# A change to a kernel

A Trainium2 kernel in Tile for eight cores. Each change is traced through the code before it is run; then its result is given, and at the end why.

## The inputs

From the reference program:

~~~python
kernel_name = 'mk_vit_tower_cls_d1_tok_img2048_r4_cd61d4'
~~~

The reference program's inputs, by name, type and shape, before any split over the cores:

~~~text
x: bfloat16 [16, 256, 64, 2]
cls_tok: bfloat16 [1, 1, 512]
L0_tok_log_dt: bfloat16 [256]
L0_tok_B_ri: bfloat16 [256, 64, 2]
L0_tok_inv_A_real: bfloat16 [256, 64]
L0_tok_A_imag: bfloat16 [256, 64]
L0_attn_gamma: bfloat16 [512]
L0_attn_beta: bfloat16 [512]
L0_attn_W_in: bfloat16 [512, 384]
L0_attn_b_in: bfloat16 [384]
L0_attn_W_out: bfloat16 [128, 512]
L0_attn_b_out: bfloat16 [512]
L0_attn_W_skip: bfloat16 [512, 512]
L0_attn_b_skip: bfloat16 [512]
L0_ffn_gate_w: bfloat16 [512, 8]
L0_ffn_w_gate: bfloat16 [8, 512, 352]
L0_ffn_w_up: bfloat16 [8, 512, 352]
L0_ffn_w_down: bfloat16 [8, 352, 512]
L0_ffn_sw_gate: bfloat16 [512, 704]
L0_ffn_sw_up: bfloat16 [512, 704]
L0_ffn_sw_down: bfloat16 [704, 512]
~~~

## The kernel

This version passes the check below. Parts that the changes do not touch are left out, as marked.

~~~python
from concourse import mybir, bass
from concourse.masks import make_identity
F32 = mybir.dt.float32
BF16 = mybir.dt.bfloat16
U32 = mybir.dt.uint32
I32 = mybir.dt.int32
ALU = mybir.AluOpType
ACTF = mybir.ActivationFunctionType
AX = mybir.AxisListType
_R = ("core_a", "core_b", "hbm")
def input_shard_spec():
    return {
        "x": (None, _R, None, None),
        "L0_tok_log_dt": (_R,),
        "L0_tok_B_ri": (_R, None, None),
        "L0_tok_inv_A_real": (_R, None),
        "L0_tok_A_imag": (_R, None),
    }
def kernel(tc, ins, outs):
    nc = tc.nc
    V, S, G, T = nc.vector, nc.scalar, nc.gpsimd, nc.tensor
    out = outs[0]
    pid_v = nc.vector.partition_id()
    pid_s = nc.sync.partition_id()
    import contextlib
    es = contextlib.ExitStack()
    with es:
        cp = es.enter_context(tc.sbuf_pool(name="const", bufs=1))
# ... lines 29 to 36 left out
        def ps(shape, dt=F32):
            return pm.tile(shape, dt, name="pm", tag="pm")
        def acc(shape, dt=F32):
            return pgu.tile(shape, dt, name="pgu", tag="pgu")
        def psy(shape, dt=F32):
            return py_.tile(shape, dt, name="py", tag="py")
        par = tp.tile([16, 4, 2, 64], BF16, name="par")
        br = tp.tile([16, 2, 64, 2], BF16, name="br")
        ldt = tp.tile([16, 2], BF16, name="ldt")
# ... lines 46 to 50 left out
        xt = tp.tile([128, 4, 128], BF16, name="xt")
        nc.sync.dma_start(out=xt[:], in_=ins["x"].rearrange("c h n r -> (c h) (n r)").rearrange("(i p) f -> p i f", p=128))
        vec = cp.tile([23, 128], BF16, name="vec")
# ... lines 54 to 57 left out
        b12 = cp.tile([2, 512], BF16, name="b12")
        nc.sync.dma_start(out=b12[0:1], in_=ins["L0_attn_b_out"][:].unsqueeze(0))
        nc.sync.dma_start(out=b12[1:2], in_=ins["L0_attn_b_skip"][:].unsqueeze(0))
        ident = cp.tile([128, 128], BF16, name="ident")
        make_identity(nc, ident[:])
        mhalf = cp.tile([128, 8], F32, name="mhalf")
        G.memset(mhalf[:], -0.5)
        junk = cp.tile([128, 1], F32, name="junk")
        S.activation(junk[:], mhalf[:, 0:1], ACTF.Exp)
        win = ap.tile([128, 4, 384], BF16, name="win")
        nc.sync.dma_start(out=win[:], in_=ins["L0_attn_W_in"].rearrange("(k p) s -> p k s", p=128))
        wskip = ap.tile([128, 4, 512], BF16, name="wskip")
        nc.sync.dma_start(out=wskip[:], in_=ins["L0_attn_W_skip"].rearrange("(k p) s -> p k s", p=128))
        wout = ap.tile([128, 512], BF16, name="wout")
        nc.sync.dma_start(out=wout[:], in_=ins["L0_attn_W_out"][:, :])
        gw = cp.tile([128, 4, 8], BF16, name="gw")
        nc.sync.dma_start(out=gw[:], in_=ins["L0_ffn_gate_w"].rearrange("(k p) s -> p k s", p=128))
        cwg = ap.tile([128, 4, 352], BF16, name="cwg")
        cwu = ap.tile([128, 4, 352], BF16, name="cwu")
        cwd = ap.tile([128, 3, 512], BF16, name="cwd")
        csg = ap.tile([128, 4, 88], BF16, name="csg")
        csu = ap.tile([128, 4, 88], BF16, name="csu")
        csd = ap.tile([88, 512], BF16, name="csd")
        G.memset(cwd[0:32, 2], 0.0)
        dyn = lambda name: ins[name][bass.ds(pid_s, 1)]
        nc.sync.dma_start(out=cwg[:], in_=dyn("L0_ffn_w_gate").rearrange("e (k p) s -> p (e k) s", p=128))
        nc.sync.dma_start(out=cwu[:], in_=dyn("L0_ffn_w_up").rearrange("e (k p) s -> p (e k) s", p=128))
        nc.sync.dma_start(out=cwd[:, 0:2], in_=ins["L0_ffn_w_down"][bass.ds(pid_s, 1), 0:256].rearrange("e (k p) s -> p (e k) s", p=128))
        nc.sync.dma_start(out=cwd[32:128, 2], in_=ins["L0_ffn_w_down"][bass.ds(pid_s, 1), 256:352].rearrange("e p s -> p (e s)"))
        nc.sync.dma_start(out=csg[:], in_=ins["L0_ffn_sw_gate"][:, bass.ds(pid_s * 88, 88)].rearrange("(k p) s -> p k s", p=128))
        nc.sync.dma_start(out=csu[:], in_=ins["L0_ffn_sw_up"][:, bass.ds(pid_s * 88, 88)].rearrange("(k p) s -> p k s", p=128))
        nc.sync.dma_start(out=csd[:], in_=ins["L0_ffn_sw_down"][bass.ds(pid_s * 88, 88), :])
        swg = cp.tile([128, 4, 704], BF16, name="swg")
        nc.sync.dma_start(out=swg[:], in_=ins["L0_ffn_sw_gate"].rearrange("(k p) s -> p k s", p=128))
        swu = cp.tile([128, 4, 704], BF16, name="swu")
        nc.sync.dma_start(out=swu[:], in_=ins["L0_ffn_sw_up"].rearrange("(k p) s -> p k s", p=128))
        wg = cp.tile([128, 8, 4, 352], BF16, name="wg")
        wu = cp.tile([128, 8, 4, 352], BF16, name="wu")
        wd = cp.tile([128, 8, 3, 512], BF16, name="wd")
        swd = cp.tile([128, 6, 512], BF16, name="swd")
        for e in range(8):
            nc.sync.dma_start(out=wg[:, e], in_=ins["L0_ffn_w_gate"][e].rearrange("(k p) s -> p k s", p=128))
            nc.sync.dma_start(out=wu[:, e], in_=ins["L0_ffn_w_up"][e].rearrange("(k p) s -> p k s", p=128))
            nc.sync.dma_start(out=wd[:, e, 0:2], in_=ins["L0_ffn_w_down"][e, 0:256].rearrange("(k p) s -> p k s", p=128))
            nc.sync.dma_start(out=wd[32:128, e, 2], in_=ins["L0_ffn_w_down"][e, 256:352])
        nc.sync.dma_start(out=swd[:, 0:5], in_=ins["L0_ffn_sw_down"][0:640, :].rearrange("(k p) s -> p k s", p=128))
        nc.sync.dma_start(out=swd[64:128, 5], in_=ins["L0_ffn_sw_down"][640:704, :])
        pP = ps([128, 5, 16], BF16)
        for k in range(2):
            T.transpose(pP[:, k], par[:, k].rearrange("g a n -> g (a n)"), ident[0:16, 0:16])
        V.tensor_copy(par[:, 2], br[:, :, :, 0])
        V.tensor_copy(par[:, 3], br[:, :, :, 1])
        ldtb = tp.tile([16, 2, 64], BF16, name="ldtb")
        S.copy(ldtb[:], ldt[:].unsqueeze(2).to_broadcast([16, 2, 64]))
        T.transpose(pP[:, 4], ldtb[:].rearrange("g a n -> g (a n)"), ident[0:16, 0:16])
        for k in range(2, 4):
            T.transpose(pP[:, k], par[:, k].rearrange("g a n -> g (a n)"), ident[0:16, 0:16])
        sm = tp.tile([128, 24, 16], F32, name="sm")
        AR, DT, AI, BR, BI, ZR, ZI, U1, ZI2, U2, DEN, Q, GR, GI, A1, A2, B1, B2, ZQ = range(19)
        f = lambda k: sm[:, k]
        S.activation(f(DT), pP[:, 4], ACTF.Exp)
        S.activation(f(AR), pP[:, 0], ACTF.Exp)
        V.tensor_copy(f(AI), pP[:, 1])
        S.copy(sm[:, BR:BI + 1], pP[:, 2:4])
        S.activation(junk[:], f(AR)[:, 0:1], ACTF.Silu)
        V.scalar_tensor_tensor(f(ZR), f(AR), -0.5, f(DT), ALU.mult, ALU.mult)
        V.scalar_tensor_tensor(f(ZI), f(AI), 0.5, f(DT), ALU.mult, ALU.mult)
# ... lines 125 to 132 left out
        va = tp.tile([128, 2, 17, 16], F32, name="va")
# ... lines 134 to 137 left out
        def cmul(eng, o, a, b_re, b_im, J, tag):
            t1 = tp.tile([128, 2, J, 16], F32, name="cm1" + tag, tag="cm1" + tag, bufs=2)
            t2 = tp.tile([128, 2, J, 16], F32, name="cm2" + tag, tag="cm2" + tag, bufs=2)
            bb = lambda z: z.unsqueeze(1).unsqueeze(1).to_broadcast([128, 2, J, 16])
            eng.tensor_tensor(t1[:], a, bb(b_re), ALU.mult)
            eng.tensor_tensor(t2[:], a, bb(b_im), ALU.mult)
            eng.tensor_tensor(o[:, 0], t1[:, 0], t2[:, 1], ALU.subtract)
            eng.tensor_tensor(o[:, 1], t1[:, 1], t2[:, 0], ALU.add)
        for k in (1, 2, 4, 8):
            cmul(V, va[:, :, k + 1:2 * k + 1], va[:, :, 1:k + 1], va[:, 0, k], va[:, 1, k], k, "v")
        vab = tp.tile([128, 2, 16, 16], BF16, name="vab")
        V.tensor_copy(vab[:], va[:, :, 0:16])
        vb = tp.tile([128, 2, 9, 16], F32, name="vb")
# ... lines 151 to 154 left out
        vbb = tp.tile([128, 2, 8, 16], BF16, name="vbb")
# ... lines 156 to 163 left out
        v0 = tp.tile([128, 2, 4, 16], F32, name="v0")
# ... lines 165 to 169 left out
        v0b = tp.tile([128, 3, 4, 16], BF16, name="v0b")
# ... lines 171 to 178 left out
        ct = tp.tile([128, 2, 16, 16], BF16, name="ct")
# ... lines 180 to 183 left out
        v1 = [tp.tile([128, 2, 8, 16, 8], BF16, name=f"v1{gh}") for gh in range(2)]
        wc = [tp.tile([128, 4, 2, 16, 8], BF16, name=f"wc{gh}") for gh in range(2)]
        hT = ap.tile([128, 4, 16, 32], BF16, name="hT")
        pks = {}
        fl = lambda z: z.rearrange("p a i g -> p (a i) g")
        def gen_w(gh):
            gs = slice(8 * gh, 8 * gh + 8)
            w1 = tp.tile([128, 4, 2, 16, 8], BF16, name="w1", tag="w1")
            w2 = tp.tile([128, 4, 2, 16, 8], BF16, name="w2", tag="w2")
            cb = fl(ct[:, :, :, gs]).unsqueeze(1).to_broadcast([128, 4, 32, 8])
            vv = lambda q: v0b[:, q, :, gs].unsqueeze(2).to_broadcast([128, 4, 32, 8])
            V.tensor_tensor(w1[:].rearrange("p l a c g -> p l (a c) g"), cb, vv(0), ALU.mult)
            V.tensor_tensor(w2[:].rearrange("p l a c g -> p l (a c) g"), cb, vv(2), ALU.mult)
            V.tensor_tensor(wc[gh][:, :, 0], w1[:, :, 0], w2[:, :, 1], ALU.add)
            V.tensor_tensor(wc[gh][:, :, 1], w2[:, :, 0], w1[:, :, 1], ALU.subtract)
        def gen_v(gh):
            gs = slice(8 * gh, 8 * gh + 8)
            for jh in range(2):
                js = slice(4 * jh, 4 * jh + 4)
                t1 = tp.tile([128, 4, 2, 16, 8], BF16, name="vt1", tag="vt1", bufs=2)
                t2 = tp.tile([128, 4, 2, 16, 8], BF16, name="vt2", tag="vt2", bufs=2)
                va_ = fl(vab[:, :, :, gs]).unsqueeze(1).to_broadcast([128, 4, 32, 8])
                vv = lambda q: vbb[:, q, js, gs].unsqueeze(2).to_broadcast([128, 4, 32, 8])
                V.tensor_tensor(t1[:].rearrange("p l a c g -> p l (a c) g"), va_, vv(0), ALU.mult)
                V.tensor_tensor(t2[:].rearrange("p l a c g -> p l (a c) g"), va_, vv(1), ALU.mult)
                V.tensor_tensor(v1[gh][:, 0, js], t1[:, :, 0], t2[:, :, 1], ALU.subtract)
                V.tensor_tensor(v1[gh][:, 1, js], t1[:, :, 1], t2[:, :, 0], ALU.add)
        def k_mm(gh):
            for a in range(2):
                pk = acc([128, 8, 4, 16])
                pa_ = slice(64 * a, 64 * a + 64)
                for g in range(8):
                    for pl in range(2):
                        T.matmul(pk[:, g], lhsT=v1[gh][pa_, pl, :, :, g],
                                 rhs=wc[gh][pa_, :, pl, :, g],
                                 start=(pl == 0), stop=(pl == 1))
                h0 = a * 16 + gh * 8
                for l in range(4):
                    eng = V.tensor_copy if l % 2 == 0 and gh == 1 else S.copy
                    eng(hT[:, l, :, h0:h0 + 8].rearrange("p c g -> p g c"), pk[:, :, l])
        gen_v(0)
        gen_v(1)
# ... lines 226 to 228 left out
        k_mm(1)
        pv = ps([128, 24], BF16)
        T.transpose(pv[:, 0:23], vec[:], ident[0:23, 0:23])
        vcol = cp.tile([128, 23], F32, name="vcol")
        S.copy(vcol[:], pv[:, 0:23])
        betab = cp.tile([128, 4], BF16, name="betab")
        S.copy(betab[:], pv[:, 4:8])
        pbi = ps([128, 3])
        for j in range(3):
            for k in range(4):
                T.matmul(pbi[:, j:j + 1], lhsT=win[:, k, 128 * j:128 * j + 128], rhs=betab[:, k:k + 1], start=(k == 0), stop=(k == 3))
        binc = cp.tile([128, 3], F32, name="binc")
        S.copy(binc[:], pbi[:])
        G.tensor_tensor(binc[:], binc[:], vcol[:, 8:11], ALU.add)
        hb0 = cp.tile([128, 1], F32, name="hb0")
# ... lines 244 to 247 left out
        ones = cp.tile([128, 128], BF16, name="ones")
        G.memset(ones[:], 1.0)
        mean = cp.tile([128, 128], F32, name="mean")
        G.memset(mean[:], 1.0 / 512)
        onef = cp.tile([128, 128], F32, name="onef")
        G.memset(onef[:], 1.0)
        iota8 = cp.tile([128, 8], F32, name="iota8")
        G.iota(iota8[:], [[1, 8]], base=0, channel_multiplier=0, allow_small_or_imprecise_dtypes=True)
        EPS = 1e-5
        def small(shape, dt=F32):
            small.n += 1
            return ap.tile(shape, dt, name=f"cl{small.n}")
        small.n = 0
        def allsum(x, w):
            p = ps([128, 1])
            j4, t = small([128, 4]), small([128, 1])
            S.activation(j4[:], x, ACTF.Copy, accum_out=t[:])
            T.matmul(p[:], lhsT=w[:], rhs=t[:], start=True, stop=True)
            r = small([128, 1])
            S.copy(r[:], p[:])
            return r
        def center(x):
            m = allsum(x, mean)
            d = small([128, 4])
            G.tensor_scalar(d[:], x, m[:, 0:1], None, ALU.subtract)
            d2 = small([128, 4])
            G.tensor_tensor(d2[:], d[:], d[:], ALU.mult)
            return d, allsum(d2[:], mean)
# ... lines 276 to 299 left out
        def top2(lg, nt, pool, tag):
            mx = pool.tile([128, nt, 8], F32, name="mx" + tag, tag="mx" + tag)
            ix = pool.tile([128, nt, 8], U32, name="ix" + tag, tag="ix" + tag)
            for j in range(nt):
                V.max(mx[:, j], lg[:, j])
                V.max_index(ix[:, j], mx[:, j], lg[:, j])
            ixf = pool.tile([128, nt, 2], F32, name="ixf" + tag, tag="ixf" + tag)
            V.tensor_copy(ixf[:], ix[:, :, 0:2])
            m12 = pool.tile([128, nt, 2, 8], BF16, name="m12" + tag, tag="m12" + tag)
            V.tensor_tensor(m12[:], iota8[:].unsqueeze(1).unsqueeze(1).to_broadcast([128, nt, 2, 8]), ixf[:].unsqueeze(3).to_broadcast([128, nt, 2, 8]), ALU.is_equal)
            return m12, mx
        def weights(eng, lg, mx, m12, nt, pool, tag, out_):
            dl = pool.tile([128, nt, 9], F32, name="dl" + tag, tag="dl" + tag)
            tt = pool.tile([128, nt, 9], F32, name="tt" + tag, tag="tt" + tag)
            ex = pool.tile([128, nt, 9], F32, name="ex" + tag, tag="ex" + tag)
            sm_ = pool.tile([128, nt], F32, name="sm" + tag, tag="sm" + tag)
            cm = pool.tile([128, nt, 8], F32, name="cm" + tag, tag="cm" + tag)
            eng.tensor_tensor(dl[:, :, 0:8], lg, mx[:, :, 0:1].to_broadcast([128, nt, 8]), ALU.subtract)
            eng.tensor_tensor(dl[:, :, 8], mx[:, :, 1], mx[:, :, 0], ALU.subtract)
            S.activation(tt[:], dl[:], ACTF.Tanh, scale=0.5)
            eng.tensor_scalar(ex[:], tt[:], -1.0, 1.0, ALU.mult, ALU.add)
            V.reciprocal(ex[:], ex[:])
            eng.tensor_scalar(tt[:], tt[:], 1.0, None, ALU.add)
            eng.tensor_tensor(ex[:], tt[:], ex[:], ALU.mult)
            V.tensor_reduce(sm_[:], ex[:, :, 0:8], AX.X, ALU.add)
            V.reciprocal(sm_[:], sm_[:])
            eng.tensor_tensor(cm[:], ex[:, :, 8:9].to_broadcast([128, nt, 8]), m12[:, :, 1], ALU.mult)
            eng.tensor_tensor(cm[:], cm[:], m12[:, :, 0], ALU.add)
            eng.tensor_tensor(out_, cm[:], sm_[:].unsqueeze(2).to_broadcast([128, nt, 8]), ALU.mult)
        CH = (0, 128, 224)
        SCH = (0, 128, 256, 384, 512, 576)
        mine = [ap.tile([128, 16], F32, name=f"mine{a}") for a in range(2)]
        every = [ap.tile([128, 8, 16], F32, name=f"every{a}") for a in range(2)]
        def cls_ffn():
            pyc = ps([128, 4])
            for o in range(4):
                for k in range(4):
                    T.matmul(pyc[:, o:o + 1], lhsT=wskip[:, k, 128 * o:128 * o + 128], rhs=x1c[:, k:k + 1], start=(k == 0), stop=False)
                T.matmul(pyc[:, o:o + 1], lhsT=wout[:, 128 * o:128 * o + 128], rhs=yc[:], start=False, stop=True)
            h1c = small([128, 4])
            S.copy(h1c[:], pyc[:])
            for r0 in (11, 15, 19):
                G.tensor_tensor(h1c[:], h1c[:], vcol[:, r0:r0 + 4], ALU.add)
            d, v = center(h1c[:])
            G.tensor_scalar(v[:], v[:], EPS, None, ALU.add)
            G.tensor_tensor(v[:], v[:], mhalf[:, 0:1], ALU.pow)
            xnc = small([128, 4], BF16)
            G.tensor_scalar(xnc[:], d[:], v[:, 0:1], None, ALU.mult)
            gx = small([128, 4, 8])
            G.tensor_tensor(gx[:], gw[:], xnc[:].unsqueeze(2).to_broadcast([128, 4, 8]), ALU.mult)
            plc = ps([128, 8])
            for k in range(4):
                T.matmul(plc[:], lhsT=onef[:], rhs=gx[:, k], start=(k == 0), stop=(k == 3))
            lgc = small([128, 8])
            S.copy(lgc[:], plc[:])
            m12c, mxc = top2(lgc[:].unsqueeze(1), 1, ap, "c")
            cbc = small([128, 1, 8])
            weights(G, lgc[:].unsqueeze(1), mxc, m12c, 1, ap, "c", cbc[:])
            wcl = small([128, 1])
            V.tensor_copy(wcl[:], cbc[:, 0, bass.ds(pid_v, 1)])
            pc1, pc2 = ps([128, 4]), ps([128, 4])
            for hc in range(4):
                for p_, we, ws in ((pc1, cwg, csg), (pc2, cwu, csu)):
                    for k in range(4):
                        if hc < 3:
                            T.matmul(p_[:, hc:hc + 1], lhsT=we[:, k, CH[hc]:CH[hc] + 128], rhs=xnc[:, k:k + 1], start=(k == 0), stop=(k == 3))
                        else:
                            T.matmul(p_[0:88, 3:4], lhsT=ws[:, k], rhs=xnc[:, k:k + 1], start=(k == 0), stop=(k == 3))
            sc, uc = small([128, 4]), small([128, 4])
            S.activation(sc[:, 0:3], pc1[:, 0:3], ACTF.Silu)
            S.activation(sc[0:88, 3:4], pc1[0:88, 3:4], ACTF.Silu)
            S.copy(uc[:, 0:3], pc2[:, 0:3])
            S.copy(uc[0:88, 3:4], pc2[0:88, 3:4])
            gcl = small([128, 4], BF16)
            G.tensor_tensor(sc[:, 0:3], sc[:, 0:3], wcl[:].to_broadcast([128, 3]), ALU.mult)
            G.tensor_tensor(gcl[:, 0:3], sc[:, 0:3], uc[:, 0:3], ALU.mult)
            G.tensor_tensor(gcl[0:88, 3:4], sc[0:88, 3:4], uc[0:88, 3:4], ALU.mult)
            pdc = ps([128, 4])
            for o in range(4):
                for hc in range(3):
                    T.matmul(pdc[:, o:o + 1], lhsT=cwd[:, hc, 128 * o:128 * o + 128], rhs=gcl[:, hc:hc + 1], start=(hc == 0), stop=False)
                T.matmul(pdc[:, o:o + 1], lhsT=csd[:, 128 * o:128 * o + 128], rhs=gcl[0:88, 3:4], start=False, stop=True)
            cpart = ap.tile([128, 4], F32, name="cpart")
            S.copy(cpart[:], pdc[:])
            call = ap.tile([128, 8, 4], F32, name="call")
            with tc.collective(replica_groups=[list(range(8))], shared_outs=[call[:]], sems=1) as cc:
                (recv,) = cc.sems
                inc = cc.remote_dma_broadcast_einops(call[:], cpart[:], remote_sem=recv, repeat="R p f -> S p R f")
                cc.wait_inc(recv, inc, acquire=[call[:]])
            ctot = ap.tile([128, 4], F32, name="ctot")
            V.tensor_reduce(ctot[:], call[:].rearrange("p q f -> p f q"), AX.X, ALU.add)
            ctb = ap.tile([128, 4], BF16, name="ctb")
            V.tensor_tensor(ctb[:], ctot[:], h1c[:], ALU.add)
            pct = ps([4, 128], BF16)
            T.transpose(pct[:], ctb[:], ident[:])
            orow = cp.tile([4, 128], BF16, name="orow")
            S.copy(orow[:], pct[:])
            nc.sync.dma_start(out=out[:, 0, :].rearrange("c (k p) -> k c p", p=128), in_=orow[:].unsqueeze(1).to_broadcast([4, 16, 128]))
        stri = cp.tile([128, 128], BF16, name="stri")
        G.affine_select(out=stri[:], in_=ones[:], pattern=[[1, 128]], compare_op=ALU.is_gt, fill=0.0, base=0, channel_multiplier=-1)
        iota = cp.tile([128, 128, 8], BF16, name="iota")
        G.iota(iota[:], [[1, 128], [0, 8]], base=0, channel_multiplier=0, allow_small_or_imprecise_dtypes=True)
        eoff = cp.tile([128, 8], F32, name="eoff")
        G.iota(eoff[:], [[128, 8]], base=-1, channel_multiplier=0, allow_small_or_imprecise_dtypes=True)
        tokid = cp.tile([128, 2], F32, name="tokid")
        G.iota(tokid[:], [[128, 2]], base=0, channel_multiplier=1, allow_small_or_imprecise_dtypes=True)
        pz = ap.tile([128, 2, 256], F32, name="pz")
        G.memset(pz[:], 0.0)
        cd = [ap.tile([128, 8, 9], F32, name=f"cd{a}") for a in range(2)]
        ce = [ap.tile([128, 8, 9], F32, name=f"ce{a}") for a in range(2)]
        for a in range(2):
            G.memset(cd[a][:, :, 0], 0.0)
            G.tensor_copy(ce[a][:, :, 0], s0[:].to_broadcast([128, 8]))
        V.memset(wd[0:32, :, 2], 0.0)
        V.memset(swd[0:64, 5], 0.0)
        ts.close()
        mp = es.enter_context(tc.sbuf_pool(name='moe', bufs=1))
        x2T = ap.tile([128, 4, 512], BF16, name="x2T")
        xnT = cp.tile([128, 4, 512], BF16, name="xnT")
        xn = mp.tile([128, 4, 512], BF16, name="xn")
        t1s = cp.tile([128, 4, 512], F32, name="t1s")
        skb = ap.tile([128, 4, 512], BF16, name="skb")
        rs2i = cp.tile([128, 4], F32, name="rs2i")
        cols = lambda i: slice(128 * i, 128 * i + 128)
        def pre(tiles):
            i0 = tiles[0]
            st = wk.tile([128, 2, 6], F32, name="st", tag="st")
            mv = wk.tile([128, 2, 2], F32, name="mv", tag="mv")
            q = wk.tile([128, 2, 2], F32, name="q", tag="q")
            rq = wk.tile([128, 2, 2], F32, name="rq", tag="rq")
            nb = wk.tile([128, 2], F32, name="nb", tag="nb")
            ph = psy([128, 2, 512], BF16)
            for j, i in enumerate(tiles):
                for l in range(4):
                    T.transpose(ph[:, j, 128 * l:128 * l + 128], hT[:, l, 4 * i:4 * i + 4].rearrange("p c h -> p (c h)"), ident[:])
            for j in range(2):
                V.bn_stats(st[:, j], ph[:, j])
            for j in range(2):
                V.bn_aggr(mv[:, j], st[:, j])
            V.tensor_scalar(q[:, :, 0], mv[:, :, 1], 1.0 + EPS, EPS * EPS, ALU.mult, ALU.add)
            V.tensor_scalar(q[:, :, 1], mv[:, :, 1], EPS, None, ALU.add)
            G.tensor_tensor(rq[:, :, 0], q[:, :, 0], mhalf[:, 0:2], ALU.pow)
            G.tensor_tensor(rq[:, :, 1], q[:, :, 1], mhalf[:, 0:2], ALU.pow)
            px = ps([128, 4, 256], BF16)
            for j in range(2):
                x2 = wk.tile([128, 512], BF16, name="x2", tag="x2")
                if j == 1:
                    V.tensor_scalar(x2[:], ph[:, j], mv[:, j, 0:1], rq[:, j, 0:1], ALU.subtract, ALU.mult)
                else:
                    V.scalar_tensor_tensor(nb[:, 0:1], mv[:, j, 0:1], -1.0, rq[:, j, 0:1], ALU.mult, ALU.mult)
                    S.activation(x2[:], ph[:, j], ACTF.Identity, bias=nb[:, 0:1], scale=rq[:, j, 0:1])
                for l in range(4):
                    T.transpose(px[:, l, 128 * j:128 * j + 128], x2[:, 128 * l:128 * l + 128], ident[:])
            c0 = 128 * i0
            S.copy(x2T[:, 0:2, c0:c0 + 256], px[:, 0:2])
            V.tensor_copy(x2T[:, 2:4, c0:c0 + 256], px[:, 2:4])
            G.tensor_tensor(rs2i[:, i0:i0 + 2], rq[:, :, 0], rq[:, :, 1], ALU.mult)
            G.tensor_tensor(rs2i[:, i0:i0 + 2], rs2i[:, i0:i0 + 2], q[:, :, 0], ALU.mult)
        dg = ap.tile([128, 512], F32, name="dg")
        ab = ap.tile([128, 512], F32, name="ab")
        th = ap.tile([128, 512], F32, name="th")
        al = ap.tile([128, 512], F32, name="al")
        hl = ap.tile([128, 2, 256], F32, name="hl")
        pr = ap.tile([128, 2, 256], F32, name="pr")
        yT = ap.tile([128, 512], BF16, name="yT")
        def gates(a):
            c0, c1 = 256 * a, 256 * a + 256
            pg = [acc([128, 256]) for _ in range(3)]
            for j in (0, 1, 2):
                for k in range(4):
                    T.matmul(pg[j][:], lhsT=wing[:, k, 128 * j:128 * j + 128], rhs=x2T[:, k, c0:c1], start=(k == 0), stop=(k == 3))
            S.activation(al[:, c0:c1], pg[0][:], ACTF.Tanh, bias=hb0[:], scale=0.5)
            V.tensor_scalar(dg[:, c0:c1], al[:, c0:c1], -0.5, 0.5, ALU.mult, ALU.add)
            V.tensor_scalar(al[:, c0:c1], al[:, c0:c1], 0.5, 0.5, ALU.mult, ALU.add)
            V.scalar_tensor_tensor(ab[:, c0:c1], pg[1][:], binc[:, 1:2], al[:, c0:c1], ALU.add, ALU.mult)
            S.activation(th[:, c0:c1], pg[2][:], ACTF.Tanh, bias=binc[:, 2:3], scale=1.0)
            dga, aba = dg[:, c0:c1], ab[:, c0:c1]
            dv = dga.rearrange("p (c h) -> p c h", h=32)
            cv = lambda z: z[:, a].rearrange("p (c h) -> p c h", h=32)
            V.tensor_copy(cv(pz)[:, :, 0], dv[:, :, 0])
            V.memset(dv[:, :, 0], 0.0)
            V.tensor_tensor_scan(pr[:, a], dga, pz[:, a], 0.0, ALU.mult, ALU.add)
            V.tensor_copy(mine[a][:, 0:8], cv(pr)[:, :, 31])
            V.tensor_tensor_scan(hl[:, a], dga, aba, 0.0, ALU.mult, ALU.add)
            V.tensor_copy(mine[a][:, 8:16], cv(hl)[:, :, 31])
            with tc.collective(replica_groups=[list(range(8))], shared_outs=[every[a][:]], sems=1) as cc:
                (recv,) = cc.sems
                inc = cc.remote_dma_broadcast_einops(every[a][:], mine[a][:], remote_sem=recv, repeat="R p f -> S p R f")
                cc.wait_inc(recv, inc, acquire=[every[a][:]])
        def skip(i):
            psk = psy([128, 512])
            for k in range(4):
                T.matmul(psk[:], lhsT=x2T[:, k, cols(i)], rhs=wskip[:, k], start=(k == 0), stop=(k == 3))
            S.activation(skb[:, i], psk[:], ACTF.Copy, scale=rs2i[:, i:i + 1])
        def carry(a):
            c0 = 256 * a
            cs = ap.tile([128, 8, 9], F32, name=f"cs{a}")
            V.tensor_copy(cd[a][:, :, 1:9], every[a][:, :, 0:8].rearrange("p q c -> p c q"))
            V.tensor_copy(ce[a][:, :, 1:9], every[a][:, :, 8:16].rearrange("p q c -> p c q"))
            fl_ = lambda z: z[:].rearrange("p c q -> p (c q)")
            V.tensor_tensor_scan(fl_(cs), fl_(cd[a]), fl_(ce[a]), 0.0, ALU.mult, ALU.add)
            cin = ap.tile([128, 8], F32, name=f"cin{a}")
            V.tensor_copy(cin[:], cs[:, :, bass.ds(pid_v, 1)].rearrange("p c o -> p (c o)"))
            hs = dg[:, c0:c0 + 256]
            V.tensor_tensor(hs.rearrange("p (c h) -> p c h", h=32), pr[:, a].rearrange("p (c h) -> p c h", h=32), cin[:].unsqueeze(2).to_broadcast([128, 8, 32]), ALU.mult)
            V.tensor_add(hs, hs, hl[:, a])
            V.tensor_mul(yT[:, c0:c0 + 256], hs, th[:, c0:c0 + 256])
        mv2 = cp.tile([128, 4, 2], F32, name="mv2")
        rn = cp.tile([128, 4], F32, name="rn")
        nb2 = cp.tile([128, 4], F32, name="nb2")
        def h1_start(i):
            pA = acc([128, 512])
            T.matmul(pA[:], lhsT=ones[0:2, :], rhs=b12[:], start=True, stop=False)
            for l in range(4):
                T.matmul(pA[:, 128 * l:128 * l + 128], lhsT=hT[:, l, 4 * i:4 * i + 4].rearrange("p c h -> p (c h)"), rhs=ident[:], start=False, stop=False)
            T.matmul(pA[:], lhsT=ident[:], rhs=skb[:, i], start=False, stop=False)
            return pA
        def h1(tiles, pAs):
            i0 = tiles[0]
            st = wk.tile([128, 2, 6], F32, name="st", tag="st")
            for j, i in enumerate(tiles):
                T.matmul(pAs[j][:], lhsT=yT[:, cols(i)], rhs=wout[:], start=False, stop=True)
                V.bn_stats(st[:, j], pAs[j][:])
            for j, i in enumerate(tiles):
                V.bn_aggr(mv2[:, i], st[:, j])
            V.tensor_scalar(rn[:, i0:i0 + 2], mv2[:, i0:i0 + 2, 1], EPS, None, ALU.add)
            G.tensor_tensor(rn[:, i0:i0 + 2], rn[:, i0:i0 + 2], mhalf[:, 0:2], ALU.pow)
            px = ps([128, 4, 256], BF16)
            for j, i in enumerate(tiles):
                if j == 1:
                    V.tensor_scalar(xn[:, i], pAs[j][:], mv2[:, i, 0:1], rn[:, i:i + 1], ALU.subtract, ALU.mult)
                else:
                    V.scalar_tensor_tensor(nb2[:, i:i + 1], mv2[:, i, 0:1], -1.0, rn[:, i:i + 1], ALU.mult, ALU.mult)
                    S.activation(xn[:, i], pAs[j][:], ACTF.Identity, bias=nb2[:, i:i + 1], scale=rn[:, i:i + 1])
                for l in range(4):
                    T.transpose(px[:, l, 128 * j:128 * j + 128], xn[:, i, 128 * l:128 * l + 128], ident[:])
            c0 = 128 * i0
            S.copy(xnT[:, 0:2, c0:c0 + 256], px[:, 0:2])
            V.tensor_copy(xnT[:, 2:4, c0:c0 + 256], px[:, 2:4])
            for j, i in enumerate(tiles):
                nc.sync.dma_start(out=xd[i // 2][128 * j:128 * j + 128, :], in_=xn[:, i])
            for j, i in enumerate(tiles):
                S.copy(t1s[:, i], pAs[j][:])
        CAP = 128
        cnt = cp.tile([128, 2, 8], F32, name="cnt")
        drop = cp.tile([128, 4, 8], F32, name="drop")
        sw = cp.tile([128, 2, 8], F32, name="sw")
        Pm = [mp.tile([128, 2, 128, 8], BF16, name=f"Pm{a}") for a in range(2)]
        idx = [cp.tile([128, 8], U32, name=f"idx{a}") for a in range(2)]
        cix = [cp.tile([128, 2, 2], U32, name=f"cix{a}") for a in range(2)]
        xd = [tc.dram_tile([256, 512], BF16, name=f"xd{a}") for a in range(2)]
        yd = [tc.dram_tile([1024, 512], BF16, name=f"yd{a}") for a in range(2)]
        def router(a):
            lg = cp.tile([128, 2, 8], F32, name=f"lg{a}")
            pl = ps([128, 2, 8])
            for j in range(2):
                for k in range(4):
                    T.matmul(pl[:, j], lhsT=xnT[:, k, cols(2 * a + j)], rhs=gw[:, k], start=(k == 0), stop=(k == 3))
            V.tensor_copy(lg[:], pl[:])
            m12, mx = top2(lg[:], 2, wk, "r")
            mm = wk.tile([128, 2, 8], BF16, name="mm", tag="mm")
            V.tensor_tensor(mm[:], m12[:, :, 0], m12[:, :, 1], ALU.add)
            pp = ps([128, 3, 8])
            T.matmul(pp[:, 0], lhsT=stri[:], rhs=mm[:, 0], start=True, stop=True)
            T.matmul(pp[:, 1], lhsT=ones[:], rhs=mm[:, 0], start=True, stop=False)
            T.matmul(pp[:, 1], lhsT=stri[:], rhs=mm[:, 1], start=False, stop=True)
            T.matmul(pp[:, 2], lhsT=ones[:], rhs=mm[:, 0], start=True, stop=False)
            T.matmul(pp[:, 2], lhsT=ones[:], rhs=mm[:, 1], start=False, stop=True)
            fl_ = lambda z: z.rearrange("p a e -> p (a e)")
            posm = wk.tile([128, 2, 8], F32, name="posm", tag="posm")
            V.scalar_tensor_tensor(posm[:], pp[:, 0:2], 1.0, mm[:], ALU.add, ALU.mult)
            posb = wk.tile([128, 2, 8], BF16, name="posb", tag="posb")
            V.tensor_scalar(posb[:], posm[:], -1.0, None, ALU.add)
            V.tensor_copy(cnt[:, a], pp[:, 2])
            for j in range(2):
                V.tensor_tensor(Pm[a][:, j], iota[:], posb[:, j].unsqueeze(1).to_broadcast([128, 128, 8]), ALU.is_equal)
            cb = wk.tile([128, 2, 8], BF16, name="cb", tag="cb")
            weights(V, lg[:], mx, m12, 2, wk, "r", cb[:])
            V.scalar_tensor_tensor(fl_(drop[:, 2 * a:2 * a + 2]), fl_(posm[:]), CAP + 0.5, fl_(cb[:]), ALU.is_gt, ALU.mult)
            tw = wk.tile([128, 2, 8, 2], BF16, name="tw", tag="tw")
            V.tensor_copy(tw[:, :, :, 0], cb[:])
            G.tensor_copy(tw[:, :, :, 1], tokid[:].unsqueeze(2).to_broadcast([128, 2, 8]))
            pw = ps([128, 8, 2])
            for e in range(8):
                for j in range(2):
                    T.matmul(pw[:, e], lhsT=Pm[a][:, j, :, e], rhs=tw[:, j, e], start=(j == 0), stop=(j == 1))
            V.tensor_copy(idx[a][:], pw[:, :, 1])
            V.tensor_copy(sw[:, a], pw[:, :, 0])
            px = wk.tile([128, 2, 8], F32, name="px8", tag="px8")
            pq = wk.tile([128, 2, 8], F32, name="pq8", tag="pq8")
            G.tensor_scalar(px[:], posm[:], CAP + 0.5, 4096.0, ALU.is_gt, ALU.mult)
            G.tensor_tensor(pq[:], posm[:], eoff[:].unsqueeze(1).to_broadcast([128, 2, 8]), ALU.add)
            G.tensor_tensor(px[:], px[:], pq[:], ALU.add)
            pr4 = wk.tile([128, 2, 2, 8], F32, name="pr4", tag="pr4")
            G.tensor_tensor(pr4[:], m12[:], px[:].unsqueeze(2).to_broadcast([128, 2, 2, 8]), ALU.mult)
            cf = wk.tile([128, 2, 2], F32, name="cf", tag="cf")
            V.tensor_reduce(cf[:], pr4[:], AX.X, ALU.add)
            V.tensor_copy(cix[a][:], cf[:])
        gsh = mp.tile([128, 6, 512], BF16, name="gsh")
        def shared_gu(a):
            c0, c1 = 256 * a, 256 * a + 256
            for hc in range(6):
                s0_ = SCH[hc]
                p1, p2 = acc([128, 256]), acc([128, 256])
                for k in range(4):
                    T.matmul(p1[:], lhsT=swg[:, k, s0_:s0_ + 128], rhs=xnT[:, k, c0:c1], start=(k == 0), stop=(k == 3))
                for k in range(4):
                    T.matmul(p2[:], lhsT=swu[:, k, s0_:s0_ + 128], rhs=xnT[:, k, c0:c1], start=(k == 0), stop=(k == 3))
                sl = wk.tile([128, 384], BF16, name="sl", tag="sl")
                S.activation(sl[:, 0:256], p1[:], ACTF.Silu)
                V.tensor_tensor(gsh[:, hc, c0:c1], p2[:], sl[:, 0:256], ALU.mult)
        def gate_up(wgf, wuf, x, g):
            p1, p2 = acc([128, 3, 128]), acc([128, 3, 128])
            for p_, wf in ((p1, wgf), (p2, wuf)):
                for hc in range(3):
                    for k in range(4):
                        T.matmul(p_[:, hc], lhsT=wf(k, slice(CH[hc], CH[hc] + 128)), rhs=x(k), start=(k == 0), stop=(k == 3))
            sl = wk.tile([128, 384], BF16, name="sl", tag="sl")
            f3 = lambda z: z[:].rearrange("p a n -> p (a n)")
            S.activation(sl[:], f3(p1), ACTF.Silu)
            V.tensor_tensor(f3(g), f3(p2), sl[:], ALU.mult)
        def fetch(a, e):
            xr = mp.tile([128, 512], BF16, name="xr", tag="xr", bufs=4)
            G.indirect_dma_start(out=xr[:], out_offset=None, in_=xd[a][:, :], in_offset=bass.IndirectOffsetOnAxis(ap=idx[a][:, e:e + 1], axis=0))
            return xr
        def gather(a, e, xr):
            pxg = ps([128, 4, 128], BF16)
            for k in range(4):
                T.transpose(pxg[:, k], xr[:, 128 * k:128 * k + 128], ident[:])
            xgT = wk.tile([128, 4, 128], BF16, name="xgT", tag="xgT")
            S.copy(xgT[:], pxg[:])
            return xgT
        def expert_gu(e, xgT):
            g = wk.tile([128, 3, 128], BF16, name="g", tag="g")
            gate_up(lambda k, c: wg[:, e, k, c], lambda k, c: wu[:, e, k, c], lambda k: xgT[:, k], g)
            return g
        def down(a, e, g):
            pyy = psy([128, 512])
            for hc in range(3):
                T.matmul(pyy[:], lhsT=g[:, hc], rhs=wd[:, e, hc], start=(hc == 0), stop=(hc == 2))
            ye = mp.tile([128, 512], BF16, name="ye", tag="ye", bufs=3)
            V.tensor_scalar(ye[:], pyy[:], sw[:, a, e:e + 1], None, ALU.mult)
            nc.sync.dma_start(out=yd[a][128 * e:128 * e + 128, :], in_=ye[:])
        yr = [mp.tile([128, 2, 512], BF16, name=f"yr{i}") for i in range(4)]
        for i in range(4):
            G.memset(yr[i][:], 0.0)
        def collect(i):
            a, j = i // 2, i % 2
            for k in range(2):
                G.indirect_dma_start(out=yr[i][:, k], out_offset=None, in_=yd[a][:, :],
                                     in_offset=bass.IndirectOffsetOnAxis(ap=cix[a][:, j, k:k + 1], axis=0),
                                     bounds_check=1023, oob_is_err=False)
        def finish(i):
            po = psy([128, 512])
            for hc in range(6):
                T.matmul(po[:], lhsT=gsh[:, hc, cols(i)], rhs=swd[:, hc], start=(hc == 0), stop=False)
            for k in range(2):
                T.matmul(po[:], lhsT=ident[:], rhs=yr[i][:, k], start=False, stop=(k == 1))
            V.tensor_tensor(ob[:, i], po[:], t1s[:, i], ALU.add)
            with tc.collective(replica_groups=[list(range(8))], shared_outs=[rcv[i][:]], sems=1) as cc:
                (recv,) = cc.sems
                inc = cc.remote_dma_broadcast_einops(rcv[i][:], ob[:, i], remote_sem=recv, repeat="R p f -> S p R f")
                cc.wait_inc(recv, inc, acquire=[rcv[i][:]])
            for c in range(4):
                nc.sync.dma_start(out=out[4 * i + c, 1:257, :].rearrange("(r h) d -> h r d", h=32), in_=rcv[i][32 * c:32 * c + 32])
        pre((0, 1))
        pre((2, 3))
        warm = acc([128, 512])
        for n in range(14):
            T.matmul(warm[:], lhsT=ident[:], rhs=hT[:, n % 4].rearrange("p c h -> p (c h)"), start=True, stop=True)
        gates(0)
        gates(1)
        skip(0)
        skip(1)
        pA = [h1_start(i) for i in range(2)]
        carry(0)
        h1((0, 1), pA)
        skip(2)
        skip(3)
        carry(1)
        pB = [h1_start(i) for i in range(2, 4)]
        router(0)
        seq = [(a, e) for a in range(2) for e in range(8)]
        xr = {q: fetch(*q) for q in seq[0:4]}
# ... lines 684 to 687 left out
        for n, q in enumerate(seq):
            if n == 8:
                ovf = mp.tile([1, 2], F32, name="ovf")
                V.tensor_reduce(ovf[:, 0:1], cnt[0:1].rearrange("p a e -> p (a e)"), AX.X, ALU.max)
                ovi = mp.tile([1, 2], I32, name="ovi")
                V.tensor_copy(ovi[:, 0:1], ovf[:, 0:1])
                nmax = nc.values_load(ovi[0:1, 0:1], min_val=0, max_val=256)
                with tc.If(nmax > CAP, preferred_fallthrough_block=False):
                    with tc.For_i(0, 8) as e:
                        dcol = wk.tile([128, 4], F32, name="dcol", tag="dcol")
                        V.tensor_copy(dcol[:], drop[:, :, bass.ds(e, 1)].rearrange("p i o -> p (i o)"))
                        for i in range(4):
                            g = mp.tile([128, 3, 128], BF16, name="gi", tag="gi", bufs=1)
                            ew = lambda w: (lambda k, c: w[:, bass.ds(e, 1), k, c].rearrange("p o c -> p (o c)"))
                            gate_up(ew(wg), ew(wu), lambda k: xnT[:, k, cols(i)], g)
                            pyy = psy([128, 512])
                            for hc in range(3):
                                T.matmul(pyy[:], lhsT=g[:, hc], rhs=wd[:, bass.ds(e, 1), hc].rearrange("p o c -> p (o c)"), start=(hc == 0), stop=(hc == 2))
                            V.scalar_tensor_tensor(t1s[:, i], pyy[:], dcol[:, i:i + 1], t1s[:, i], ALU.mult, ALU.add)
            if n == 1:
                router(1)
            if n == 3:
                cls_ffn()
                ats.close()
                lp = es.enter_context(tc.sbuf_pool(name='late', bufs=1, side="right"))
                ob = lp.tile([128, 4, 512], BF16, name="ob")
                rcv = [lp.tile([128, 8, 512], BF16, name=f"rcv{i}") for i in range(4)]
# ... lines 715 to 722 left out
            if n == 8:
                collect(0)
                collect(1)
            if n == 11:
                finish(0)
            if n == 12:
                finish(1)
# ... lines 730 to 736 left out
~~~

## The check

Each version is built for the chip and then run in the instruction-level simulator with its race detector on. The run must end, and the outputs must be finite and agree with the reference within bounds. A version can fail by a data race, a semaphore race, a deadlock, NaN or inf, wrong values, a read of memory that it has not written, or a refusal by the build. The simulator fills memory that was never written with NaN and refuses most reads of bytes that still belong to an earlier tile. Tile gives a tile its slot at its first write; tiles of one tag take their slots in the order in which the code first writes them, while other ready work may be reordered; a deadlock over slots is found when the kernel is built.

## Change 1, to the kernel above

~~~diff
--- before.py
+++ after.py
@@ -22,6 +22,7 @@
     out = outs[0]
     pid_v = nc.vector.partition_id()
     pid_s = nc.sync.partition_id()
+    pid_g = nc.gpsimd.partition_id()
     import contextlib
     es = contextlib.ExitStack()
     with es:
@@ -95,13 +96,24 @@
         wu = cp.tile([128, 8, 4, 352], BF16, name="wu")
         wd = cp.tile([128, 8, 3, 512], BF16, name="wd")
         swd = cp.tile([128, 6, 512], BF16, name="swd")
-        for e in range(8):
+        def load_expert(e):
             nc.sync.dma_start(out=wg[:, e], in_=ins["L0_ffn_w_gate"][e].rearrange("(k p) s -> p k s", p=128))
             nc.sync.dma_start(out=wu[:, e], in_=ins["L0_ffn_w_up"][e].rearrange("(k p) s -> p k s", p=128))
             nc.sync.dma_start(out=wd[:, e, 0:2], in_=ins["L0_ffn_w_down"][e, 0:256].rearrange("(k p) s -> p k s", p=128))
             nc.sync.dma_start(out=wd[32:128, e, 2], in_=ins["L0_ffn_w_down"][e, 256:352])
-        nc.sync.dma_start(out=swd[:, 0:5], in_=ins["L0_ffn_sw_down"][0:640, :].rearrange("(k p) s -> p k s", p=128))
-        nc.sync.dma_start(out=swd[64:128, 5], in_=ins["L0_ffn_sw_down"][640:704, :])
+        for e in range(4):
+            load_expert(e)
+        def load_rest(z):
+            for e in range(4, 8):
+                for w in (wg, wu):
+                    V.tensor_copy(w[0:1, e, 0, 0:1], z)
+                V.tensor_copy(wd[0:1, e, 0, 0:1], z)
+                V.tensor_copy(wd[32:33, e, 2, 0:1], z)
+                load_expert(e)
+            V.tensor_copy(swd[0:1, 0, 0:1], z)
+            V.tensor_copy(swd[64:65, 5, 0:1], z)
+            nc.sync.dma_start(out=swd[:, 0:5], in_=ins["L0_ffn_sw_down"][0:640, :].rearrange("(k p) s -> p k s", p=128))
+            nc.sync.dma_start(out=swd[64:128, 5], in_=ins["L0_ffn_sw_down"][640:704, :])
         pP = ps([128, 5, 16], BF16)
         for k in range(2):
             T.transpose(pP[:, k], par[:, k].rearrange("g a n -> g (a n)"), ident[0:16, 0:16])
@@ -219,7 +231,7 @@
                                  start=(pl == 0), stop=(pl == 1))
                 h0 = a * 16 + gh * 8
                 for l in range(4):
-                    eng = V.tensor_copy if l % 2 == 0 and gh == 1 else S.copy
+                    eng = V.tensor_copy if a == 1 and gh == 1 else S.copy
                     eng(hT[:, l, :, h0:h0 + 8].rearrange("p c g -> p g c"), pk[:, :, l])
         gen_v(0)
         gen_v(1)
@@ -336,7 +348,7 @@
                 for k in range(4):
                     T.matmul(pyc[:, o:o + 1], lhsT=wskip[:, k, 128 * o:128 * o + 128], rhs=x1c[:, k:k + 1], start=(k == 0), stop=False)
                 T.matmul(pyc[:, o:o + 1], lhsT=wout[:, 128 * o:128 * o + 128], rhs=yc[:], start=False, stop=True)
-            h1c = small([128, 4])
+            h1c = cp.tile([128, 4], F32, name="h1c")
             S.copy(h1c[:], pyc[:])
             for r0 in (11, 15, 19):
                 G.tensor_tensor(h1c[:], h1c[:], vcol[:, r0:r0 + 4], ALU.add)
@@ -352,11 +364,41 @@
                 T.matmul(plc[:], lhsT=onef[:], rhs=gx[:, k], start=(k == 0), stop=(k == 3))
             lgc = small([128, 8])
             S.copy(lgc[:], plc[:])
-            m12c, mxc = top2(lgc[:].unsqueeze(1), 1, ap, "c")
-            cbc = small([128, 1, 8])
-            weights(G, lgc[:].unsqueeze(1), mxc, m12c, 1, ap, "c", cbc[:])
+            def tree(o, z, op):
+                a_, b_ = small([128, 4]), small([128, 2])
+                G.tensor_tensor(a_[:], z[:, 0:4], z[:, 4:8], op)
+                G.tensor_tensor(b_[:], a_[:, 0:2], a_[:, 2:4], op)
+                G.tensor_tensor(o, b_[:, 0:1], b_[:, 1:2], op)
+            def first_max(z):
+                m, c, i_ = small([128, 1]), small([128, 8]), small([128, 1])
+                tree(m[:], z, ALU.max)
+                G.tensor_tensor(c[:], z, m[:].to_broadcast([128, 8]), ALU.is_lt)
+                G.tensor_scalar(c[:], c[:], 64.0, None, ALU.mult)
+                G.tensor_tensor(c[:], c[:], iota8[:], ALU.add)
+                tree(i_[:], c, ALU.min)
+                G.tensor_tensor(c[:], iota8[:], i_[:].to_broadcast([128, 8]), ALU.is_equal)
+                return m, c
+            m1, c1 = first_max(lgc[:])
+            l2 = small([128, 8])
+            G.tensor_scalar(l2[:], c1[:], -3e38, None, ALU.mult)
+            G.tensor_tensor(l2[:], l2[:], lgc[:], ALU.add)
+            m2, c2 = first_max(l2[:])
+            dl = small([128, 9])
+            G.tensor_scalar(dl[:, 0:8], lgc[:], m1[:, 0:1], None, ALU.subtract)
+            G.tensor_tensor(dl[:, 8:9], m2[:], m1[:], ALU.subtract)
+            tt, ex = small([128, 9]), small([128, 9])
+            S.activation(tt[:], dl[:], ACTF.Tanh, scale=0.5)
+            G.tensor_scalar(ex[:], tt[:], -1.0, 1.0, ALU.mult, ALU.add)
+            G.tensor_scalar(tt[:], tt[:], 1.0, None, ALU.add)
+            G.tensor_tensor(ex[:], tt[:], ex[:], ALU.divide)
+            sm_ = small([128, 1])
+            S.activation(l2[:], ex[:, 0:8], ACTF.Copy, accum_out=sm_[:])
+            G.tensor_scalar(c2[:], c2[:], ex[:, 8:9], None, ALU.mult)
+            G.tensor_tensor(c1[:], c1[:], c2[:], ALU.add)
+            cw = small([128, 1])
+            G.tensor_copy(cw[:], c1[:, bass.ds(pid_g, 1)])
             wcl = small([128, 1])
-            V.tensor_copy(wcl[:], cbc[:, 0, bass.ds(pid_v, 1)])
+            G.tensor_tensor(wcl[:], cw[:], sm_[:], ALU.divide)
             pc1, pc2 = ps([128, 4]), ps([128, 4])
             for hc in range(4):
                 for p_, we, ws in ((pc1, cwg, csg), (pc2, cwu, csu)):
@@ -381,20 +423,23 @@
                 T.matmul(pdc[:, o:o + 1], lhsT=csd[:, 128 * o:128 * o + 128], rhs=gcl[0:88, 3:4], start=False, stop=True)
             cpart = ap.tile([128, 4], F32, name="cpart")
             S.copy(cpart[:], pdc[:])
-            call = ap.tile([128, 8, 4], F32, name="call")
+            call = cp.tile([128, 8, 4], F32, name="call")
             with tc.collective(replica_groups=[list(range(8))], shared_outs=[call[:]], sems=1) as cc:
                 (recv,) = cc.sems
                 inc = cc.remote_dma_broadcast_einops(call[:], cpart[:], remote_sem=recv, repeat="R p f -> S p R f")
                 cc.wait_inc(recv, inc, acquire=[call[:]])
-            ctot = ap.tile([128, 4], F32, name="ctot")
+            return h1c, call
+        def cls_out(h1c, call):
+            ctot = cp.tile([128, 4], F32, name="ctot")
             V.tensor_reduce(ctot[:], call[:].rearrange("p q f -> p f q"), AX.X, ALU.add)
-            ctb = ap.tile([128, 4], BF16, name="ctb")
+            ctb = cp.tile([128, 4], BF16, name="ctb")
             V.tensor_tensor(ctb[:], ctot[:], h1c[:], ALU.add)
             pct = ps([4, 128], BF16)
             T.transpose(pct[:], ctb[:], ident[:])
             orow = cp.tile([4, 128], BF16, name="orow")
             S.copy(orow[:], pct[:])
             nc.sync.dma_start(out=out[:, 0, :].rearrange("c (k p) -> k c p", p=128), in_=orow[:].unsqueeze(1).to_broadcast([4, 16, 128]))
+        cls_state = cls_ffn()
         stri = cp.tile([128, 128], BF16, name="stri")
         G.affine_select(out=stri[:], in_=ones[:], pattern=[[1, 128]], compare_op=ALU.is_gt, fill=0.0, base=0, channel_multiplier=-1)
         iota = cp.tile([128, 128, 8], BF16, name="iota")
@@ -440,7 +485,7 @@
             V.tensor_scalar(q[:, :, 1], mv[:, :, 1], EPS, None, ALU.add)
             G.tensor_tensor(rq[:, :, 0], q[:, :, 0], mhalf[:, 0:2], ALU.pow)
             G.tensor_tensor(rq[:, :, 1], q[:, :, 1], mhalf[:, 0:2], ALU.pow)
-            px = ps([128, 4, 256], BF16)
+            px = [ps([128, 2, 256], BF16) for _ in range(2)]
             for j in range(2):
                 x2 = wk.tile([128, 512], BF16, name="x2", tag="x2")
                 if j == 1:
@@ -449,10 +494,10 @@
                     V.scalar_tensor_tensor(nb[:, 0:1], mv[:, j, 0:1], -1.0, rq[:, j, 0:1], ALU.mult, ALU.mult)
                     S.activation(x2[:], ph[:, j], ACTF.Identity, bias=nb[:, 0:1], scale=rq[:, j, 0:1])
                 for l in range(4):
-                    T.transpose(px[:, l, 128 * j:128 * j + 128], x2[:, 128 * l:128 * l + 128], ident[:])
+                    T.transpose(px[l // 2][:, l % 2, 128 * j:128 * j + 128], x2[:, 128 * l:128 * l + 128], ident[:])
             c0 = 128 * i0
-            S.copy(x2T[:, 0:2, c0:c0 + 256], px[:, 0:2])
-            V.tensor_copy(x2T[:, 2:4, c0:c0 + 256], px[:, 2:4])
+            S.copy(x2T[:, 0:2, c0:c0 + 256], px[0][:])
+            V.tensor_copy(x2T[:, 2:4, c0:c0 + 256], px[1][:])
             G.tensor_tensor(rs2i[:, i0:i0 + 2], rq[:, :, 0], rq[:, :, 1], ALU.mult)
             G.tensor_tensor(rs2i[:, i0:i0 + 2], rs2i[:, i0:i0 + 2], q[:, :, 0], ALU.mult)
         dg = ap.tile([128, 512], F32, name="dg")
@@ -491,6 +536,8 @@
             for k in range(4):
                 T.matmul(psk[:], lhsT=x2T[:, k, cols(i)], rhs=wskip[:, k], start=(k == 0), stop=(k == 3))
             S.activation(skb[:, i], psk[:], ACTF.Copy, scale=rs2i[:, i:i + 1])
+        pidc = ap.tile([128, 1], F32, name="pidc")
+        V.tensor_copy(pidc[:], iota8[:, bass.ds(pid_v, 1)])
         def carry(a):
             c0 = 256 * a
             cs = ap.tile([128, 8, 9], F32, name=f"cs{a}")
@@ -524,7 +571,7 @@
                 V.bn_aggr(mv2[:, i], st[:, j])
             V.tensor_scalar(rn[:, i0:i0 + 2], mv2[:, i0:i0 + 2, 1], EPS, None, ALU.add)
             G.tensor_tensor(rn[:, i0:i0 + 2], rn[:, i0:i0 + 2], mhalf[:, 0:2], ALU.pow)
-            px = ps([128, 4, 256], BF16)
+            px = [ps([128, 2, 256], BF16) for _ in range(2)]
             for j, i in enumerate(tiles):
                 if j == 1:
                     V.tensor_scalar(xn[:, i], pAs[j][:], mv2[:, i, 0:1], rn[:, i:i + 1], ALU.subtract, ALU.mult)
@@ -532,10 +579,10 @@
                     V.scalar_tensor_tensor(nb2[:, i:i + 1], mv2[:, i, 0:1], -1.0, rn[:, i:i + 1], ALU.mult, ALU.mult)
                     S.activation(xn[:, i], pAs[j][:], ACTF.Identity, bias=nb2[:, i:i + 1], scale=rn[:, i:i + 1])
                 for l in range(4):
-                    T.transpose(px[:, l, 128 * j:128 * j + 128], xn[:, i, 128 * l:128 * l + 128], ident[:])
+                    T.transpose(px[l // 2][:, l % 2, 128 * j:128 * j + 128], xn[:, i, 128 * l:128 * l + 128], ident[:])
             c0 = 128 * i0
-            S.copy(xnT[:, 0:2, c0:c0 + 256], px[:, 0:2])
-            V.tensor_copy(xnT[:, 2:4, c0:c0 + 256], px[:, 2:4])
+            S.copy(xnT[:, 0:2, c0:c0 + 256], px[0][:])
+            V.tensor_copy(xnT[:, 2:4, c0:c0 + 256], px[1][:])
             for j, i in enumerate(tiles):
                 nc.sync.dma_start(out=xd[i // 2][128 * j:128 * j + 128, :], in_=xn[:, i])
             for j, i in enumerate(tiles):
@@ -666,7 +713,7 @@
         pre((2, 3))
         warm = acc([128, 512])
         for n in range(14):
-            T.matmul(warm[:], lhsT=ident[:], rhs=hT[:, n % 4].rearrange("p c h -> p (c h)"), start=True, stop=True)
+            T.matmul(warm[:], lhsT=ident[:], rhs=hT[:, 3].rearrange("p c h -> p (c h)"), start=True, stop=True)
         gates(0)
         gates(1)
         skip(0)
@@ -677,6 +724,7 @@
         skip(2)
         skip(3)
         carry(1)
+        load_rest(every[1][0:1, 0, 0:1])
         pB = [h1_start(i) for i in range(2, 4)]
         router(0)
         seq = [(a, e) for a in range(2) for e in range(8)]
@@ -707,7 +755,6 @@
             if n == 1:
                 router(1)
             if n == 3:
-                cls_ffn()
                 ats.close()
                 lp = es.enter_context(tc.sbuf_pool(name='late', bufs=1, side="right"))
                 ob = lp.tile([128, 4, 512], BF16, name="ob")
@@ -723,6 +770,8 @@
             if n == 8:
                 collect(0)
                 collect(1)
+            if n == 10:
+                cls_out(*cls_state)
             if n == 11:
                 finish(0)
             if n == 12:
~~~

### Trace

1. The diff in order.
 - Adds `pid_g`, a GpSimd partition id.
 - Splits the weight loads: experts 0 to 3 stay early. Experts 4 to 7 and `swd` move into `load_rest(z)`, with one-element VectorE writes before each DMA.
 - `k_mm`: which engine evacuates `pk` into `hT`.
 - `h1c` and `call` move from `ap` to `cp`.
 - The class token's `top2`/`weights` become GpSimd trees and divides over `small` tiles.
 - `cls_ffn` is split at its collective; `ctot` and `ctb` go to `cp`.
 - `cls_ffn()` runs before `ts.close()`, `cls_out` at n == 10.
 - `pre` and `h1`: one `px` bank becomes two tiles of tag `pm`.
 - Adds `pidc`, changes the warm matmul's operand, calls `load_rest` after `carry(1)`.

2. Weight bytes. Do experts 4 to 7 have a writer before each read? For e = 4, `load_expert(4)` writes all of `wg[:, 4]`, `wu[:, 4]`, `wd[:, 4, 0:2]` and `wd[32:128, 4, 2]`. The remaining `wd[0:32, 4, 2]` comes from `V.memset(wd[0:32, :, 2], 0.0)`, still printed. For e = 7 the same. `swd[:, 0:5]`, `swd[64:128, 5]` and the memset of `swd[0:64, 5]` cover all six chunks. The first expert read of index 4 is at n = 4 of `seq`, `finish` reads `swd` from n = 11, and the overflow loop runs at n = 8; all are traced after `load_rest`. The printed calls before it (`h1`, `skip`, `carry`) read none of these tiles.

3. Do the one-element writes leave a wrong value? `V.tensor_copy(wd[32:33, e, 2, 0:1], z)` puts a carry value on partition 32, and the DMA `wd[32:128, e, 2]` covers that byte. `wd[0:1, e, 0, 0:1]` lies inside `wd[:, e, 0:2]`; `swd[64:65, 5, 0:1]` inside `swd[64:128, 5]`; `swd[0:1, 0, 0:1]` inside `swd[:, 0:5]`; `w[0:1, e, 0, 0:1]` inside `w[:, e]`. Every one is overwritten, and the write-after-write dependence orders copy, then DMA. Shapes are [1,1] on both sides, fp32 to bf16 on VectorE. Starts 0, 32 and 64 are quadrant starts, and each copy has a single SBUF input, so the two-input quadrant hazard in the Trainium skill does not arise.

4. Is `z` valid? `z = every[1][0:1, 0, 0:1]` is filled by the collective in `gates(1)`, whose `wait_inc` acquires it, and `carry(1)` already reads that tile. `ap` closes at n == 3, after `load_rest`. Could the sync queue then block itself? The load DMAs wait for VectorE, which waits for `gates(1)`. That chain needs `x2T`, `wing` and peers, none of which needs a DMA behind `load_rest`. The stores to `xd[0]` from `h1((0, 1))` are traced before it. No cycle appears.

5. `k_mm`: for gh = 1, a = 0, ScalarE copies l = 0..3; for a = 1, VectorE does. Columns `h0:h0+8` are disjoint: 0 and 16 for gh = 0, 8 and 24 for gh = 1. All of `hT` is still written. One engine per `pk` also removes two readers in one bank.

6. Class-token operands. `x1c`, `yc` and `s0` have their definitions in omitted lines. `s0` is read directly after the new call, in the `ce` loop, so the state block precedes it; `x1c` and `yc` are closure names of the same chain, not settled by printed text. `iota8`, `mhalf`, `vcol`, `onef`, `gw`, `cwg`, `csd` and `ident` are printed earlier. `wk` is no longer needed in this path.

7. `first_max` by hand: logits with maximum at 5. Tree: 8 to 4 to 2 to 1 gives m. `is_lt` gives 0 at 5 and 1 elsewhere; times 64 plus iota gives 5 at index 5 and at least 64 elsewhere; min is 5; `is_equal` gives one-hot 5. Ties take the lower index. `l2 = -3e38 * c1 + lgc` stays finite in fp32 for ordinary logits, so the second call yields m2 and a different one-hot.

8. The weight. `dl` is lg − m1 in columns 0..7, m2 − m1 in column 8: nine columns written. `tt = tanh(dl/2)` is at most 0, so `1 - tt` is at least 1 and the divide cannot hit zero. `ex` is computed from `tt` before `tt` gains 1, and their quotient is exp(dl). The ScalarE accumulator sums eight exponentials into `sm_`. `c2 * ex[8] + c1`, selected by `pid_g`, over `sm_` equals the removed formula: top-one exponential 1, top-two exp(m2 − m1). `l2` as the ScalarE output is reused after its last read by `first_max`; the dependence is tracked.

9. Are the GpSimd operands legal? All are SBUF tiles; the PSUM results `plc` and `pyc` are first copied by ScalarE. Max, min, compares and divide are elementwise on fp32. The Trainium skill does not say which ALU ops GpSimd lacks; `ALU.pow` on it is printed already. The dynamic slice `c1[:, bass.ds(pid_g, 1)]` uses GpSimd's own id on a GpSimd instruction, as `pid_v` does on VectorE. No instruction crosses partitions, so the Q7 ordering hazard has no instance.

10. Collective moved. All eight cores issue cls, gates 0, gates 1, finish in the same order, each with its own `sems=1`. `call` sits in `cp`, which never closes, so a late peer write cannot hit reused bytes, and `cls_out` at n = 10 reads after the acquire. `cpart` stays in `ap`, whose close must follow the send. `h1c` in `cp` survives `ats.close()`; so do `ctot`, `ctb` and `orow`. `out[:, 0, :]` is disjoint from `out[:, 1:257, :]`.

11. PSUM slots. `px` becomes two tiles of 2·256·2 = 1024 B, one bank each. `pc1` and `pc2` already need two live `pm` slots, so at least two exist. First writes: j = 0, l = 0 takes px[0], l = 2 takes px[1]. With two slots, the following `ps` waits for the ScalarE or VectorE copy, which needs only x2 or xn and the transposes; no later tile is needed first. Columns l % 2 and 128·j tile both halves fully: x2T rows 0:2 from px[0], 2:4 from px[1]. The order matches.

12. Small items. `pidc` is written and never read. The warm matmul reads `hT[:, 3]`, fully written. Space: `cp` gains some 220 B per partition, `ap` a few hundred more; pool depths are in omitted lines, so no total can be formed, and growth is small.

13. Weighing. The riskiest new access is the late weight load behind marker writes; it closes because every marker byte lies inside a following `load_expert` or `swd` DMA, and the readers come after. The residue is GpSimd divide legality, the unseen `x1c`/`yc` lines and a tight space total. A pass is the forecast.

Verdict before the run: it passes the check (chance of passing: 80 in 100).

### Result

The version was refused by the build.

~~~text
AssertionError: tensor_tensor on nc.gpsimd: max with in0 dt.float32, in1 dt.float32 and out dt.float32 has no Pool-engine datapath: with a floating-point out the Pool engine runs only pow, or add, subtract and mult on floating-point inputs (neuron-cc: NCC_IBIR766 "the Pool engine only supports pow/add/subtract/mult for float TensorTensor", or NCC_IXCG966 / NCC_IXCG083 when in0 is a 32- or 64-bit integer); use nc.vector.tensor_tensor
~~~

## Trying a fix

The build refuses a `tensor_tensor` on `nc.gpsimd` whose op is `max` with in0, in1 and out all float32. With a float out, Pool's `tensor_tensor` takes only pow, add, subtract and mult. The first such call is in `tree`, reached by `tree(m[:], z, ALU.max)` inside `first_max(lgc[:])`; `a_`, `b_` and `m` come from `small`, whose default is F32. The change set this off by replacing `top2`, whose max ran on VectorE. The same slip stands in `tree(i_[:], c, ALU.min)`, in the `is_lt` and `is_equal` compares, and in both `ALU.divide` lines. A repair needs a legal engine for selection and a legal quotient. VectorE is the engine that the message names; `V.reciprocal` plus a GpSimd mult is the printed form in `weights`, so all other arithmetic stays on GpSimd.

~~~diff
--- before.py
+++ after.py
@@ -367,15 +367,15 @@
             def tree(o, z, op):
                 a_, b_ = small([128, 4]), small([128, 2])
-                G.tensor_tensor(a_[:], z[:, 0:4], z[:, 4:8], op)
-                G.tensor_tensor(b_[:], a_[:, 0:2], a_[:, 2:4], op)
-                G.tensor_tensor(o, b_[:, 0:1], b_[:, 1:2], op)
+                V.tensor_tensor(a_[:], z[:, 0:4], z[:, 4:8], op)
+                V.tensor_tensor(b_[:], a_[:, 0:2], a_[:, 2:4], op)
+                V.tensor_tensor(o, b_[:, 0:1], b_[:, 1:2], op)
             def first_max(z):
                 m, c, i_ = small([128, 1]), small([128, 8]), small([128, 1])
                 tree(m[:], z, ALU.max)
-                G.tensor_tensor(c[:], z, m[:].to_broadcast([128, 8]), ALU.is_lt)
+                V.tensor_tensor(c[:], z, m[:].to_broadcast([128, 8]), ALU.is_lt)
                 G.tensor_scalar(c[:], c[:], 64.0, None, ALU.mult)
                 G.tensor_tensor(c[:], c[:], iota8[:], ALU.add)
                 tree(i_[:], c, ALU.min)
-                G.tensor_tensor(c[:], iota8[:], i_[:].to_broadcast([128, 8]), ALU.is_equal)
+                V.tensor_tensor(c[:], iota8[:], i_[:].to_broadcast([128, 8]), ALU.is_equal)
                 return m, c
             m1, c1 = first_max(lgc[:])
@@ -391,5 +391,6 @@
             G.tensor_scalar(ex[:], tt[:], -1.0, 1.0, ALU.mult, ALU.add)
             G.tensor_scalar(tt[:], tt[:], 1.0, None, ALU.add)
-            G.tensor_tensor(ex[:], tt[:], ex[:], ALU.divide)
+            V.reciprocal(ex[:], ex[:])
+            G.tensor_tensor(ex[:], tt[:], ex[:], ALU.mult)
             sm_ = small([128, 1])
             S.activation(l2[:], ex[:, 0:8], ACTF.Copy, accum_out=sm_[:])
@@ -399,5 +400,6 @@
             G.tensor_copy(cw[:], c1[:, bass.ds(pid_g, 1)])
             wcl = small([128, 1])
-            G.tensor_tensor(wcl[:], cw[:], sm_[:], ALU.divide)
+            V.reciprocal(sm_[:], sm_[:])
+            G.tensor_tensor(wcl[:], cw[:], sm_[:], ALU.mult)
             pc1, pc2 = ps([128, 4]), ps([128, 4])
             for hc in range(4):
~~~

After the patch every GpSimd `tensor_tensor` on floats in this path is add, subtract or mult, and `max`, `min` and the compares run on VectorE with operands starting at partition 0. Both reciprocals act on values of at least 1. No tile is added, so the space total does not move. The build stopped at its first refusal, so the tight pools, the marker writes and the earlier collective are still untested; they carry most of the remaining risk. Chance of passing: 77 in 100.

The patched version passed the check.

The run confirms that the build accepts the new placement and that the outputs agree; it was not on a chip. It cures the fault. It gives up part of the GpSimd routing: sixteen selection instructions and two reciprocals enter the VectorE queue. The forecast's "add, subtract or mult" omits `G.tensor_tensor(v[:], v[:], mhalf[:, 0:1], ALU.pow)`, also in this path and legal. No hunk was tested alone.

## Why change 1 failed

The deciding rule comes from the message: an operation that VectorE has is not thereby one that the Pool engine's floating-point `tensor_tensor` has. Before the change these lines were protected by their engine: `top2` kept max and `is_equal` on `V`, and `weights`, even when called with `G`, sent its reciprocals to `V`.

On a chip. The build refuses this version, so no program exists and nothing reaches a chip.

The trace in hindsight. Step 9 went wrong. It reached the exact place, asked whether the operands are legal, and closed with "Max, min, compares and divide are elementwise on fp32", then leaned on "`ALU.pow` on it is printed already". Being elementwise says nothing about whether the engine has the operation, and pow licenses only pow.

The printed code gave a hint: every printed GpSimd `tensor_tensor` before the change uses add, subtract, mult or pow. The diff introduced five operations new to that engine's `tensor_tensor`, which deserved a list of their own. Of the five, step 13 named only divide, as residue, and still forecast a pass. The patched version keeps the trees, moves the selection's max, min and compares to VectorE, and turns each divide into a VectorE reciprocal and a GpSimd mult, so the selection method that step 7 worked by hand is the one that passed.

Step 6 ends with a small slip: the class-token path did not use `wk` before the change either, since its `top2` and `weights` calls were given `ap`. Step 12's "a few hundred more" for `ap` is too high as a net figure: with each tile padded to 32 B per partition, the 21 tiles added there take 768 B and the 14 that leave it free 640 B, so `ap` grows by 128 B.

To carry over. When a change moves arithmetic to GpSimd, list each ALU operation by instruction form and output dtype: a floating-point `tensor_tensor` there has only add, subtract, mult and pow, so max, min and compares need another engine or another form, and a divide is best written as a VectorE reciprocal and a mult, as in the patch.
